# A change to a kernel

A Trainium2 kernel in Tile for eight cores. Each change is traced through the code before it is run; then its result is given, and at the end why.

## The inputs

From the reference program:

~~~python
kernel_name = 'mk_seq_preln_d1_jaxref_r8_2bed22'
~~~

The reference program's inputs, by name, type and shape, before any split over the cores:

~~~text
L0_attn_x: bfloat16 [2, 2048, 128]
L0_attn_in_proj_w: bfloat16 [128, 512]
L0_attn_conv_w: bfloat16 [256, 4]
L0_attn_conv_b: bfloat16 [256]
L0_attn_x_proj_w: bfloat16 [256, 40]
L0_attn_dt_proj_w: bfloat16 [8, 256]
L0_attn_dt_proj_b: bfloat16 [256]
L0_attn_A_log: bfloat16 [256, 16]
L0_attn_D: bfloat16 [256]
L0_attn_out_proj_w: bfloat16 [256, 128]
L0_attn_ln_g: bfloat16 [128]
L0_attn_ln_b: bfloat16 [128]
L0_ffn_centroids: bfloat16 [8, 128]
L0_ffn_gamma: bfloat16 [8, 128]
L0_ffn_beta: bfloat16 [8, 128]
L0_ffn_W1: bfloat16 [8, 512, 128]
L0_ffn_b1: bfloat16 [8, 512]
L0_ffn_W2: bfloat16 [8, 128, 512]
L0_ffn_b2: bfloat16 [8, 128]
~~~

## The kernel

This version passes the check below.

~~~python
from concourse import mybir
import concourse.bass as bass
F32 = mybir.dt.float32
BF = mybir.dt.bfloat16
U32 = mybir.dt.uint32
AF = mybir.ActivationFunctionType
OP = mybir.AluOpType
RG = [list(range(8))]
NCH = 4
TC = 512
TL = 64
PAD = 32
EPS = 1e-5
NEG = -1e30
DLY = 1
LOOK = 4
def input_shard_spec():
    return {
        "L0_attn_dt_proj_w": (None, "core_b"),
        "L0_attn_dt_proj_b": ("core_b",),
        "L0_attn_A_log": ("core_b", "hbm"),
        "L0_attn_D": ("core_b",),
    }
def kernel(tc, ins, outs):
    nc = tc.nc
    V, S, G, PE, SY = nc.vector, nc.scalar, nc.gpsimd, nc.tensor, nc.sync
    I = {k[3:]: v[tuple(slice(None) for _ in v.shape)] for k, v in ins.items()}
    out = outs[0][:, :, :]
    from contextlib import ExitStack
    with ExitStack() as st:
        P = st.enter_context(tc.sbuf_pool(name="const", bufs=1))
        W = st.enter_context(tc.sbuf_pool(name="work", bufs=2))
        DR = st.enter_context(tc.tile_pool(name="dr", bufs=1, space=bass.MemoryType.DRAM))
        PJ = st.enter_context(tc.psum_pool(name="pj", bufs=3))
        YP = st.enter_context(tc.psum_pool(name="yp", bufs=1))
        TR = st.enter_context(tc.psum_pool(name="tr", bufs=1))
        HP = st.enter_context(tc.psum_pool(name="hp", bufs=2))
        MO = st.enter_context(tc.psum_pool(name="mo", bufs=1))
        xb = P.tile([128, PAD + NCH * TC], BF, name="xb")
        w1t = P.tile([128, 8, 512], BF, name="w1t")
        w2t = P.tile([128, 8, 512], BF, name="w2t")
        mb = P.tile([128, 8, 512], BF, name="mb")
        ys = P.tile([128, NCH, 8, TL], BF, name="ys")
        yr = P.tile([128, NCH, 8, TL], BF, name="yr")
        fs_ = P.tile([128, NCH, 128], BF, name="fs_")
        fin = P.tile([128, NCH, 8, 128], BF, name="fin")
        st.enter_context(tc.manual_schedule())
        cc = st.enter_context(tc.collective(replica_groups=RG, shared_outs=[xb[:, PAD:], w1t[:], w2t[:], mb[0:32], yr[:], fin[:]], sems=3 * NCH + 2))
        SX, SW, SYR, SF, SW2 = cc.sems[0:NCH], cc.sems[NCH], cc.sems[NCH + 1:2 * NCH + 1], cc.sems[2 * NCH + 1:3 * NCH + 1], cc.sems[3 * NCH + 1]
        one = P.tile([128, 1], F32, name="one")
        G.memset(one[:], 1.0)
        idf = P.tile([128, 128], F32, name="idf")
        G.memset(idf[:], 1.0)
        G.affine_select(out=idf[:], in_=idf[:], compare_op=OP.is_equal, fill=0.0, base=0,
                        pattern=[[-1, 128]], channel_multiplier=1)
        nh = P.tile([128, 8], F32, name="nh")
        G.memset(nh[:], -0.5)
        iou = P.tile([128, 8], U32, name="iou")
        G.iota(iou[:], pattern=[[1, 8]], base=0, channel_multiplier=0)
        ohT = [P.tile([128, 128], BF, name=f"ohT{k}") for k in range(2)]
        pidg = G.partition_id()
        gb = (pidg >> 1) & 1
        go = 1 - gb
        rowa = P.tile([6, 128], BF, name="rowa")
        G.dma_start(out=rowa[2:4, :], in_=I["attn_conv_b"].rearrange("(b d) -> b d", b=2))
        G.dma_start(out=rowa[4:5, :], in_=I["attn_dt_proj_b"].unsqueeze(0))
        G.dma_start(out=rowa[5:6, :], in_=I["attn_D"].unsqueeze(0))
        x0 = P.tile([128, 2, 4, 128], BF, name="x0")
        xv0 = I["attn_x"].rearrange("b (c p k) d -> b c p k d", c=NCH, k=4)
        SY.dma_start(out=x0[:, 0], in_=xv0[0, 0])
        SY.dma_start(out=x0[:, 1], in_=xv0[1, 0])
        rows = P.tile([10, 128], BF, name="rows")
        alog = P.tile([128, 8], BF, name="alog")
        cwb = P.tile([128, 2, 512], BF, name="cwb")
        dtw = P.tile([8, 128], BF, name="dtw")
        ip = P.tile([128, 2, 2, 128], BF, name="ip")
        wx = P.tile([128, 2, 40], BF, name="wx")
        S.dma_start(out=rowa[0:1, :], in_=I["attn_ln_g"].unsqueeze(0))
        S.dma_start(out=cwb[:].rearrange("p b f -> p (b f)"),
                    in_=I["attn_conv_w"].rearrange("d k -> (d k)").unsqueeze(0).broadcast_to((128, 1024)))
        S.dma_start(out=alog[:], in_=I["attn_A_log"][:, :])
        S.dma_start(out=rowa[1:2, :], in_=I["attn_ln_b"].unsqueeze(0))
        S.activation(one[:], one[:], AF.Sqrt)
        SY.dma_start(out=ip[:].rearrange("p z b d -> p (z b d)"), in_=I["attn_in_proj_w"][:, :])
        SY.dma_start(out=wx[:], in_=I["attn_x_proj_w"].rearrange("(b d) c -> d b c", b=2))
        pid = SY.partition_id()
        xt = P.tile([128, NCH, 128], BF, name="xt")
        xv = I["attn_x"].rearrange("b (c r t) d -> b r t c d", c=NCH, r=8)
        SY.dma_start(out=xt[0:64, :, :], in_=xv[0, bass.ds(pid, 1)].squeeze(0))
        SY.dma_start(out=xt[64:128, :, :], in_=xv[1, bass.ds(pid, 1)].squeeze(0))
        SY.dma_start(out=dtw[:], in_=I["attn_dt_proj_w"][:, :])
        w1r = P.tile([128, 4, 128], BF, name="w1r")
        SY.dma_start(out=w1r[:], in_=I["ffn_W1"][bass.ds(pid, 1)].squeeze(0).rearrange("(k f) d -> f k d", k=4))
        w2r = P.tile([128, 512], BF, name="w2r")
        SY.dma_start(out=w2r[:], in_=I["ffn_W2"][bass.ds(pid, 1)].squeeze(0))
        SY.dma_start(out=rows[0:1, :], in_=I["ffn_gamma"][bass.ds(pid, 1), :])
        SY.dma_start(out=rows[1:2, :], in_=I["ffn_beta"][bass.ds(pid, 1), :])
        SY.dma_start(out=rows[2:10, :], in_=I["ffn_centroids"][:, :])
        b1t = P.tile([32, 512], BF, name="b1t")
        SY.dma_start(out=b1t[:], in_=I["ffn_b1"][bass.ds(pid, 1), :].broadcast_to((32, 512)))
        wo = P.tile([128, 2, 128], BF, name="wo")
        SY.dma_start(out=wo[:], in_=I["attn_out_proj_w"].rearrange("(b d) m -> d b m", b=2))
        b2 = P.tile([128, 128], BF, name="b2")
        wrm = P.tile([128, 512], BF, name="wrm")
        V.memset(wrm[:], 0.0)
        V.memset(b2[:], 0.0)
        SY.dma_start(out=b2[0:8, :], in_=I["ffn_b2"][:, :])
        idb = P.tile([128, 128], BF, name="idb")
        sel = P.tile([16, 8, 128], BF, name="sel")
        avg = P.tile([128, 128], F32, name="avg")
        V.memset(xb[:, 0:PAD], 0.0)
        V.memset(avg[:], 1.0 / 128)
        pidv = V.partition_id()
        va = (pidv >> 2) & 1
        vb = (pidv >> 1) & 1
        vo = 1 - vb
        vh = pidv & 1
        pids = S.partition_id()
        sb = (pids >> 1) & 1
        so = 1 - sb
        sh = pids & 1
        def warm(k):
            for _ in range(k):
                w = PJ.tile([128, 512], F32, name="wps", tag="pj")
                PE.matmul(w[:], wrm[:, 0:128], wrm[:], start=True, stop=True)
        def lnstat(src, name):
            st6 = P.tile([128, 4, 6], F32, name="st" + name)
            mv = P.tile([128, 4, 2], F32, name="mv" + name)
            for c in range(4):
                V.bn_stats(st6[:, c, :], src[:, c, :])
            for c in range(4):
                V.bn_aggr(mv[:, c, :], st6[:, c, :])
            rs = P.tile([128, 2, 4], F32, name="rs" + name)
            V.tensor_scalar(rs[:, 0, :], mv[:, :, 1], 1.0 + EPS, EPS * EPS, OP.mult, OP.add)
            V.tensor_scalar(rs[:, 1, :], mv[:, :, 1], EPS, None, OP.add)
            return mv, rs
        warm(16)
        pa = P.tile([128, 6], F32, name="pa")
        xh = P.tile([128, 4, 128], F32, name="xh")
        x0o = x0[:, bass.ds(va, 1)].squeeze(1)
        mv0, rs0 = lnstat(x0o, "a")
        rq0 = P.tile([128, 2, 4], F32, name="rq0")
        S.activation(rq0[:], rs0[:], AF.Sqrt)
        am = P.tile([128, 8], F32, name="am")
        S.activation(am[:], alog[:], AF.Exp)
        wk = P.tile([128, 2, 4, 128], BF, name="wk")
        for j, v in ((0, gb), (1, go)):
            G.tensor_tensor(wk[:, j, :, :], ip[:, 0, bass.ds(v, 1), :].broadcast_to((128, 4, 128)),
                            cwb[:, bass.ds(v, 1), :].squeeze(1).rearrange("p (d k) -> p k d", k=4), OP.mult)
        for t in ohT:
            G.memset(t[:], 0.0)
        G.memset(mb[64:128].rearrange("p e f -> p (e f)").bitcast(F32), 0.0)
        wxx = P.tile([128, 2, 24], BF, name="wxx")
        for s, v in ((0, sb), (1, so)):
            S.activation(wxx[:, s, 0:8], wx[:, bass.ds(v, 1), 0:8].squeeze(1), AF.Copy)
            S.activation(wxx[:, s, 8:24].rearrange("p (s n) -> p s n", s=2),
                         wx[:, bass.ds(v, 1), 8:40].squeeze(1).rearrange("p (s h n) -> p s h n", s=2, h=2)[:, :, bass.ds(sh, 1), :].squeeze(2), AF.Copy)
        V.tensor_copy(idb[:], idf[:])
        rr0 = P.tile([128, 2, 4], F32, name="rr0")
        V.reciprocal(rr0[:], rq0[:])
        tph = [PJ.tile([128, 2, 128], F32, name="tp", tag="pj") for _ in range(2)]
        for k in range(4):
            V.tensor_scalar(xh[:, k, :], x0o[:, k, :], mv0[:, k, 0:1], rr0[:, 0, k:k + 1], OP.subtract, OP.mult)
            if k == 2:
                pps0 = TR.tile([128, 6], BF, name="pps0", tag="tr")
                PE.transpose(pps0[:], rowa[:], idb[0:6, 0:6])
            PE.transpose(tph[k // 2][:, k % 2, :], xh[:, k, :], idf[:])
        V.tensor_copy(pa[:], pps0[:])
        LNG, LNB, DTB, DD = pa[:, 0:1], pa[:, 1:2], pa[:, 4:5], pa[:, 5:6]
        xb0 = xb[:, PAD:PAD + TC].rearrange("p (t k) -> p k t", k=4)
        for j in range(2):
            V.tensor_scalar(xb0[:, 2 * j:2 * j + 2, :], tph[j][:], LNG, LNB, OP.mult, OP.add)
        wdT = P.tile([8, 2, 128], BF, name="wdT")
        wdp = HP.tile([8, 2, 128], BF, name="wdp", tag="hp")
        for s in range(2):
            PE.transpose(wdp[:, s, :], wxx[:, s, 0:8], idb[:])
        S.activation(wdT[:], wdp[:], AF.Copy)
        wdq = HP.tile([128, 2, 128], F32, name="wdq", tag="hp")
        for s in range(2):
            PE.matmul(wdq[:, s, :], wdT[:, s, :], dtw[:], start=True, stop=True)
        S.activation(one[:], one[:], AF.Silu)
        CB = P.tile([128, 2], F32, name="cb")
        V.tensor_copy(CB[:, 0:1], pa[:, 2:4][:, bass.ds(vb, 1)])
        V.tensor_copy(CB[:, 1:2], pa[:, 2:4][:, bass.ds(vo, 1)])
        mv, rsb = lnstat(xt, "b")
        rr = P.tile([128, 2, 4], F32, name="rr")
        G.tensor_tensor(rr[:, 0, 1:4], rsb[:, 0, 1:4], nh[:, 0:3], OP.pow)
        G.memset(mb[32:64].rearrange("p e f -> p (e f)").bitcast(F32), 0.0)
        wd = P.tile([128, 2, 2, 128], BF, name="wd")
        V.tensor_copy(wd[:, 0], wdq[:])
        V.tensor_tensor(wd[:, 1], wdq[:], wd[:, 0], OP.subtract)
        wz = P.tile([128, 128], BF, name="wz")
        xs = P.tile([128, NCH, 2, 4, TL], BF, name="xs")
        tpx = MO.tile([128, 3, 128], F32, name="tpx", tag="mop")
        def xn_prep():
            for c in range(1, NCH):
                V.tensor_scalar(xh[:, c, :], xt[:, c, :], mv[:, c, 0:1], rr[:, 0, c:c + 1], OP.subtract, OP.mult)
                PE.transpose(tpx[:, c - 1, :], xh[:, c, :], idf[:])
        def xn_send(c):
            src = tpx[:, c - 1, :].rearrange("p (a t) -> p a t", a=2).unsqueeze(2).broadcast_to((128, 2, 4, TL))
            V.tensor_scalar(xs[:, c], src, LNG, LNB, OP.mult, OP.add)
            dst = xb[:, PAD + c * TC:PAD + (c + 1) * TC].rearrange("p (r t) -> p r t", r=8)
            inc = cc.remote_dma_broadcast_einops(dst, xs[:, c].rearrange("p a x t -> p (a x) t"), remote_sem=SX[c],
                                                 rearrange="R p S f -> S p R f")
            cc.wait_inc(SX[c], inc, acquire=[xb[:, PAD + c * TC:PAD + (c + 1) * TC]])
        ddg = P.tile([128, 128], BF, name="ddg")
        dh = P.tile([128, 1], F32, name="dh")
        ic = P.tile([32, 2], F32, name="ic")
        btb = P.tile([128, 32], BF, name="btb")
        cen = P.tile([128, 8], F32, name="cen")
        pc = P.tile([128, 10], F32, name="pc")
        GAM, BET, CEN = pc[:, 0:1], pc[:, 1:2], pc[:, 2:10]
        def diag():
            V.tensor_scalar(dh[:], DD, 0.5, None, OP.mult)
            V.tensor_scalar(ddg[:], idb[:], dh[:], None, OP.mult)
        def late_params():
            pps = TR.tile([128, 10], BF, name="pps", tag="tr")
            PE.transpose(pps[:], rows[:], idb[0:10, 0:10])
            V.tensor_copy(pc[:], pps[:])
            V.tensor_copy(btb[:], pc[:, 1:2].broadcast_to((128, 32)))
        def centroids():
            cm = TR.tile([128, 8], F32, name="cm", tag="tr")
            PE.matmul(cm[:], avg[:], CEN, start=True, stop=True)
            V.tensor_tensor(cen[:], CEN, cm[:], OP.subtract)
        uo = P.tile([128, NCH, TC], BF, name="uo")
        ux = P.tile([128, NCH, TC], BF, name="ux")
        zs = P.tile([128, NCH, TC], F32, name="zs")
        dbc = P.tile([16, NCH, TC], BF, name="dbc")
        de = P.tile([128, NCH, TC], F32, name="de")
        du = P.tile([128, NCH, TC], BF, name="du")
        xv1 = P.tile([128, NCH, 128], F32, name="xv1")
        def conv(c, s, pool=PJ, tag="pj"):
            dst = (uo, ux)[s]
            ps = pool.tile([128, TC], F32, name="ps" if tag == "pj" else tag, tag=tag)
            for k in range(4):
                o = PAD + c * TC - 3 + k
                PE.matmul(ps[:], wk[:, s, k, :], xb[:, o:o + TC], start=(k == 0), stop=(k == 3))
            S.activation(dst[:, c, :], ps[:], AF.Silu, bias=CB[:, s:s + 1])
        def zproj(c):
            ps = PJ.tile([128, TC], F32, name="ps", tag="pj")
            PE.matmul(ps[:], wz[:], xb[:, PAD + c * TC:PAD + (c + 1) * TC], start=True, stop=True)
            S.activation(zs[:, c, :], ps[:], AF.Silu)
        dps = {}
        def dtproj(c):
            ps = PJ.tile([128, TC], F32, name="psd", tag="pj")
            for i, (x, s, j) in enumerate(((uo, 0, 0), (uo, 0, 1), (ux, 1, 0), (ux, 1, 1))):
                PE.matmul(ps[:], wd[:, j, s, :], x[:, c, :], start=(i == 0), stop=(i == 3))
            dps[c] = ps
        xps = {}
        def xproj(c):
            ps = PJ.tile([16, TC], F32, name="psx", tag="pj")
            PE.matmul(ps[:], wxx[:, 0, 8:24], uo[:, c, :], start=True, stop=False)
            PE.matmul(ps[:], wxx[:, 1, 8:24], ux[:, c, :], start=False, stop=True)
            xps[c] = ps
            if c > 1:
                S.activation(dbc[:, c, :], ps[:], AF.Copy)
        def xcopy(c):
            V.tensor_copy(dbc[:, c, :], xps[c][:])
        def softplus(c):
            S.activation(de[:, c, :], dps[c][:], AF.Softplus, bias=DTB)
        def dumul(c):
            (V if c <= 1 else G).tensor_tensor(du[:, c, :], de[:, c, :], uo[:, c, :], OP.mult)
        bc = {}
        scr = {}
        def bstore(c):
            scr[c] = DR.tile([16, TC], BF, name=f"scr{c}")
            SY.dma_start(out=scr[c][:], in_=dbc[:, c, :])
        def bload(c, *parts, after=None):
            for s in parts:
                bc[c, s] = W.tile([128, 4, TC], BF, name=f"bc{s}")
                ld = SY.dma_start(out=bc[c, s][:], in_=scr[c][s * 4:s * 4 + 4, :].unsqueeze(0).broadcast_to((128, 4, TC)))
                if after is not None:
                    tc.add_manual_dep(ld.ins, after.ins.name, mybir.DependencyInfo(mybir.DependencyClass.Sync, mybir.DependencyReason.DATA),
                                      reason="keeps the DMA queues free for the exchange")
        das, hh, yps = {}, {}, {}
        def expo(c, n):
            da = W.tile([128, TC], F32, name="da", bufs=8)
            S.activation(da[:], de[:, c, :], AF.Exp, scale=am[:, n:n + 1])
            das[c, n] = da
        bps = {}
        def bsel(n):
            bps[n] = HP.tile([128, TC], F32, name="bp", tag="hp")
            PE.matmul(bps[n][:], sel[:, n, :], dbc[:, 0, :], start=True, stop=True)
        dbs = {}
        def dbu(c, n):
            db = W.tile([128, TC], BF, name="db", bufs=4)
            V.tensor_tensor(db[:], du[:, c, :], bps[n][:] if c == 0 and n < 4 else bc[c, n // 4][:, n % 4, :], OP.mult)
            dbs[c, n] = db
        def scan(c, n):
            h = W.tile([128, TC], BF, name="h", bufs=12)
            init = 0.0 if c == 0 else hh[c - 1, n][:, TC - 1:TC]
            si[c, n] = V.tensor_tensor_scan(h[:], das[c, n][:], dbs[c, n][:], init, OP.mult, OP.add)
            hh[c, n] = h
            if c > 0 or n > 1:
                qmul(c, n)
        def qmul(c, n):
            q = W.tile([128, TC], BF, name="q", bufs=8)
            (V if c == NCH - 1 and n == 7 else G).tensor_tensor(q[:], hh[c, n][:], bc[c, 2 + n // 4][:, n % 4, :], OP.mult)
            qs[c, n] = q
        qs, si = {}, {}
        def acc(i):
            c, n = i // 8, i % 8
            if n == 0:
                yps[c] = YP.tile([128, TC], F32, name="yp")
                PE.matmul(yps[c][:], ddg[:], uo[:, c, :], start=True, stop=False)
            PE.matmul(yps[c][:], idb[:], qs[c, n][:], start=False, stop=(n == 7))
        def yout(c):
            V.tensor_tensor(ys[:, c].rearrange("p s t -> p (s t)"), yps[c][:], zs[:, c, :], OP.mult)
            inc = cc.remote_dma_broadcast_einops(yr[:, c], ys[:, c], remote_sem=SYR[c], rearrange="R p S f -> S p R f")
            cc.wait_inc(SYR[c], inc, acquire=[yr[:, c]])
        m = {}
        def moe_steps(c):
            d = m[c] = {}
            t = lambda name, sh, dt=F32: d.setdefault(name, W.tile(sh, dt, name=name))
            tail = c == NCH - 1
            def po():
                d["po"] = TR.tile([128, 128], F32, name="po", tag="tr")
                for a in range(2):
                    for k in range(4):
                        PE.matmul(d["po"][a * 64:(a + 1) * 64, :], yr[:, c, 4 * a + k, :], wo[:, k // 2, :], start=(k == 0), stop=(k == 3))
            def x1():
                V.tensor_tensor(t("x1", [128, 128])[:], d["po"][:], xv1[:, c, :], OP.add)
                tp = TR.tile([128, 128], F32, name="tpf", tag="tr")
                PE.transpose(tp[:], d["x1"][:], idf[:])
                S.activation(t("xT", [128, 128])[:], tp[:], AF.Copy)
                if not tail:
                    score()
            def score():
                d["sc"] = TR.tile([128, 8], F32, name="sc", tag="tr")
                PE.matmul(d["sc"][:], d["xT"][:], cen[:], start=True, stop=True)
            def stats():
                V.bn_stats(t("s6", [128, 6])[:], d["x1"][:])
            def var():
                V.bn_aggr(t("m2", [128, 2])[:], d["s6"][:])
                r2, m2 = t("r2", [128, 2]), d["m2"]
                V.tensor_scalar(r2[:, 0:1], m2[:, 1:2], 1.0 + EPS, EPS * EPS, OP.mult, OP.add)
                V.tensor_scalar(r2[:, 1:2], m2[:, 1:2], EPS, None, OP.add)
                G.tensor_tensor(t("r3", [128, 2])[:], r2[:], nh[:, 0:2], OP.pow)
            def norm():
                x1, m2, r3 = d["x1"], d["m2"], d["r3"]
                V.tensor_scalar(t("fb", [128, 128], BF)[:], x1[:], m2[:, 0:1], r3[:, 0:1], OP.subtract, OP.mult)
                fbp = PJ.tile([128, 128], BF, name="fbp", tag="pj")
                PE.transpose(fbp[:], d["fb"][:], idb[:])
                S.activation(t("fbT", [128, 128], BF)[:], fbp[:], AF.Copy)
                t("hd", [128, 32, 128], BF)
            def resid():
                x1, m2, r3 = d["x1"], d["m2"], d["r3"]
                G.tensor_scalar(t("f", [128, 128])[:], x1[:], m2[:, 0:1], r3[:, 1:2], OP.subtract, OP.mult)
                G.tensor_tensor(x1[:], x1[:], d["f"][:], OP.add)
            def top():
                if tail:
                    d["scs"] = d["sc"]
                else:
                    V.tensor_copy(t("scs", [128, 8])[:], d["sc"][:])
                V.max(t("mx", [128, 8])[:], d["scs"][:])
            def gate():
                V.tensor_scalar(t("al", [128, 1])[:], d["mx"][:, 0:1], d["r3"][:, 1:2], None, OP.mult)
                S.activation(d["al"][:], d["al"][:], AF.Exp, scale=-1.0)
            def onehot():
                V.max_index(t("ix", [128, 8], U32)[:], d["mx"][:], d["scs"][:])
                V.tensor_tensor(t("oh", [128, 8], BF)[:], iou[:], d["ix"][:, 0:1].broadcast_to((128, 8)), OP.is_equal)
                ohp = PJ.tile([8, 128], BF, name="ohp", tag="pj")
                PE.transpose(ohp[:], d["oh"][:], idb[:])
                S.activation(ohT[c % 2][0:8, :], ohp[:], AF.Copy)
            def gate0():
                V.tensor_scalar(d["al"][:], d["al"][:], 1.0, None, OP.add)
            def gate1():
                V.reciprocal(d["al"][:], d["al"][:])
            e = lambda *ks: (lambda: [m5(c, k) for k in ks])
            out = lambda: m6(c)
            d["e"] = e
            if tail:
                p = m[c - 1]["e"]
                return {0: [po, x1, p(6), score, stats, var, p(7), top, onehot, norm, resid, gate, p(8), lambda: m6(c - 1),
                            e(0), gate0, gate1, e(1, 2, 3, 4, 5, 6, 7, 8), out]}
            if c == NCH - 2:
                return {6: [po], 7: [x1, stats], 8: [var], 9: [top], 10: [norm, onehot], 11: [e(0), resid], 12: [e(1)], 13: [gate, e(2)],
                        14: [e(3)], 16: [e(4), gate0, gate1, e(5)]}
            if c == 1:
                return {8: [po], 9: [x1, stats], 10: [var], 11: [top], 12: [norm, onehot], 13: [gate, resid, e(0)], 14: [e(1)], 15: [e(2)], 16: [e(3)],
                        17: [e(4)], 18: [gate0, e(5)], 19: [gate1, e(6)], 20: [e(7)], 21: [e(8)], 24: [out]}
            return {8: [po], 9: [x1, stats], 10: [var], 11: [top], 12: [norm, onehot], 13: [gate, resid], 14: [e(0)], 15: [e(1)], 16: [e(2)],
                    17: [e(3)], 19: [gate0, e(4)], 20: [e(5)], 21: [gate1], 22: [e(6)], 23: [e(7)], 24: [e(8)], 27: [out]}
        def m5(c, e):
            d = m[c]
            if e < 8:
                hp = HP.tile([128, 4, 128], F32, name="hp", tag="hp")
                for k in range(4):
                    PE.matmul(hp[:, k, :], w1t[:, e, k * 128:(k + 1) * 128], d["fbT"][:], start=True, stop=False)
                    PE.matmul(hp[:, k, :], mb[:, e, k * 128:(k + 1) * 128], ohT[c % 2][:], start=False, stop=True)
                if c == NCH - 1 and e % 2 or c == NCH - 2 and e == 5:
                    V.tensor_scalar(d["hd"][:, e * 4:e * 4 + 4, :], hp[:], 0.0, None, OP.max)
                else:
                    S.activation(d["hd"][:, e * 4:e * 4 + 4, :], hp[:], AF.Relu)
            if e == 0:
                d["mo"] = MO.tile([128, 128], F32, name="mop", tag="mop")
                PE.matmul(d["mo"][:], ohT[c % 2][:], b2[:], start=True, stop=False)
            else:
                for j in range(4 * (e - 1), 4 * e):
                    PE.matmul(d["mo"][:], d["hd"][:, j, :], w2t[:, e - 1, (j % 4) * 128:(j % 4 + 1) * 128],
                              start=False, stop=(j == 31))
        ov = out.rearrange("b (c r t) d -> c b t r d", c=NCH, r=8)
        def m6(c):
            d = m[c]
            V.scalar_tensor_tensor(fs_[:, c, :], d["mo"][:], d["al"][:], d["x1"][:], OP.mult, OP.add)
            inc = cc.remote_dma_broadcast_einops(fin[:, c], fs_[:, c], remote_sem=SF[c], repeat="R p f -> S p R f")
            cc.wait_inc(SF[c], inc, acquire=[fin[:, c]])
            for b in range(2):
                (SY, S)[b if c == NCH - 1 else 0].dma_start(out=ov[c, b], in_=fin[b * 64:(b + 1) * 64, c])
        wn = P.tile([128, 1024], BF, name="wn")
        wr = P.tile([128, 512], BF, name="wr")
        bm = P.tile([32, 512], BF, name="bm")
        t1s = []
        def weights0():
            t1 = TR.tile([128, 1024], BF, name="t1", tag="tr")
            for k in range(4):
                PE.transpose(t1[:, k * 128:(k + 1) * 128], w1r[:, k, :], idb[:])
                PE.transpose(t1[:, 512 + k * 128:512 + (k + 1) * 128], w2r[:, k * 128:(k + 1) * 128], idb[:])
            t1s.append(t1)
        def weights():
            t1, = t1s
            V.tensor_copy(wr[:], t1[:, 0:512])
            V.tensor_copy(wn[:, 512:1024], t1[:, 512:1024])
            V.tensor_scalar(wn[:, 0:512], wr[:], GAM, None, OP.mult)
        def bias():
            bp = TR.tile([32, 512], F32, name="bp1", tag="tr")
            PE.matmul(bp[:], btb[:], wr[:], start=True, stop=False)
            PE.matmul(bp[:], idb[0:32, 0:32], b1t[:], start=False, stop=True)
            bps[-1] = bp
        def bias1():
            bp = bps[-1]
            V.memset(ic[:], 0.0)
            V.tensor_copy(ic[:, 0:1], idf[0:32, bass.ds(pidv, 1)])
            V.tensor_scalar(ic[0:8, 1:2], ic[0:8, 0:1], 1.0, -NEG, OP.subtract, OP.mult)
            V.tensor_scalar(bm[:], bp[:], ic[:, 0:1], ic[:, 1:2], OP.mult, OP.add)
        def w1_send():
            inc = cc.remote_dma_broadcast_einops(w1t[:], wn[:, 0:512], remote_sem=SW, repeat="R p f -> S p R f")
            cc.wait_inc(SW, inc, acquire=[w1t[:]])
        def w2_send():
            inc = cc.remote_dma_broadcast_einops(w2t[:], wn[:, 512:1024], remote_sem=SW2, repeat="R p f -> S p R f")
            inc += cc.remote_dma_broadcast_einops(mb[0:32], bm[:], remote_sem=SW2, repeat="R p f -> S p R f")
            cc.wait_inc(SW2, inc, acquire=[w2t[:], mb[0:32]])
        def xres(c):
            G.tensor_scalar(xv1[:, c, :], xt[:, c, :], mv[:, c, 0:1], rr[:, 1, c:c + 1], OP.subtract, OP.mult)
            G.tensor_tensor(xv1[:, c, :], xv1[:, c, :], xt[:, c, :], OP.add)
        conv(0, 0)
        conv(0, 1)
        S.activation(one[:], one[:], AF.Softplus)
        V.tensor_scalar(am[:], am[:], -1.0, None, OP.mult)
        V.tensor_copy(wz[:], ip[:, 1, bass.ds(vb, 1), :].squeeze(1))
        V.tensor_copy(sel[:, 0:4], idb[0:16, 0:4].unsqueeze(2).broadcast_to((16, 4, 128)))
        late_params()
        dtproj(0)
        xn_prep()
        xproj(0)
        xn_send(1)
        V.tensor_copy(dbc[:, 0, :], xps[0][:])
        weights0()
        bstore(0)
        bsel(0)
        bsel(1)
        softplus(0)
        dumul(0)
        dbu(0, 0)
        xn_send(2)
        xn_send(3)
        bload(0, 2, 1)
        for n in range(8):
            expo(0, n)
        block = [lambda: (bsel(2), conv(1, 0), conv(1, 1), zproj(0), weights(), bsel(3), conv(2, 0, MO, "mop"), bload(0, 3), qmul(0, 0)),
                 lambda: (conv(2, 1), xproj(1), bias(), conv(3, 0, HP, "hp"), qmul(0, 1), diag()),
                 lambda: (xcopy(1), bstore(1), bload(1, 0, 2, 1, 3), zproj(1), conv(3, 1, HP, "hp")),
                 lambda: (zproj(2), zproj(3), bias1()), lambda: (centroids(), dtproj(1), warm(1)),
                 lambda: (softplus(1), dtproj(2), dumul(1)),
                 lambda: (softplus(2), dtproj(3), softplus(3), [expo(1, k) for k in range(LOOK)], [acc(k) for k in range(5)], warm(2)),
                 lambda: (acc(5), acc(6), warm(2), w1_send())]
        steps = {}
        def moe(slot):
            for p in range(NCH):
                if p in steps:
                    for f in steps[p].get(slot - 16 * (p + 1), ()):
                        f()
        for c in range(NCH):
            if c > 0:
                steps[c - 1] = moe_steps(c - 1)
            for n in range(8):
                i = c * 8 + n
                last = c == 0 and n == 7
                if i + 1 < NCH * 8 and not last:
                    dbu((i + 1) // 8, (i + 1) % 8)
                if c == 3 and n == 1:
                    yout(2)
                moe(2 * i)
                scan(c, n)
                if n == 1 and 0 < c < 3:
                    yout(c - 1)
                    if c == 1:
                        w2_send()
                if c == 0:
                    block[n]()
                    if n == 2:
                        G.tensor_tensor(rr[:, 1, :], rsb[:, 1, :], nh[:, 0:4], OP.pow)
                else:
                    acc(i - DLY)
                    warm(((3, 3, 3, 3, 3, 3, 3, 0), (0, 0, 0, 0, 2, 3, 0, 0), (0, 0, 0, 2, 2, 0, 0, 0))[c - 1][n])
                    if n == 0:
                        xres(c - 1)
                    if n == 3 and c < 3:
                        dumul(c + 1)
                    if i + LOOK < NCH * 8:
                        expo((i + LOOK) // 8, (i + LOOK) % 8)
                    if n == 2 and c < 3:
                        xproj(c + 1)
                        bstore(c + 1)
                    if 3 <= n < 7 and c + 1 < NCH:
                        bload(c + 1, (0, 2, 1, 3)[n - 3], after=si[c, n])
                if last:
                    dbu(1, 0)
                moe(2 * i + 1)
        xres(NCH - 1)
        acc(NCH * 8 - 1)
        yout(NCH - 1)
        moe(2 * NCH * 8)
        for f in moe_steps(NCH - 1)[0]:
            f()
~~~

## The check

Each version is built for the chip and then run in the instruction-level simulator with its race detector on. The run must end, and the outputs must be finite and agree with the reference within bounds. A version can fail by a data race, a semaphore race, a deadlock, NaN or inf, wrong values, a read of memory that it has not written, or a refusal by the build. The simulator fills memory that was never written with NaN and refuses most reads of bytes that still belong to an earlier tile. Tile gives a tile its slot at its first write; tiles of one tag take their slots in the order in which the code first writes them, while other ready work may be reordered; a deadlock over slots is found when the kernel is built.

## Change 1, to the kernel above

~~~diff
--- before.py
+++ after.py
@@ -55,16 +55,19 @@
                         pattern=[[-1, 128]], channel_multiplier=1)
         nh = P.tile([128, 8], F32, name="nh")
         G.memset(nh[:], -0.5)
+        neg = P.tile([128, 1], F32, name="neg")
+        G.memset(neg[:], -1.0)
         iou = P.tile([128, 8], U32, name="iou")
         G.iota(iou[:], pattern=[[1, 8]], base=0, channel_multiplier=0)
         ohT = [P.tile([128, 128], BF, name=f"ohT{k}") for k in range(2)]
         pidg = G.partition_id()
         gb = (pidg >> 1) & 1
         go = 1 - gb
-        rowa = P.tile([6, 128], BF, name="rowa")
-        G.dma_start(out=rowa[2:4, :], in_=I["attn_conv_b"].rearrange("(b d) -> b d", b=2))
-        G.dma_start(out=rowa[4:5, :], in_=I["attn_dt_proj_b"].unsqueeze(0))
-        G.dma_start(out=rowa[5:6, :], in_=I["attn_D"].unsqueeze(0))
+        rowa = P.tile([2, 128], BF, name="rowa")
+        rowb = P.tile([4, 128], BF, name="rowb")
+        G.dma_start(out=rowb[0:2, :], in_=I["attn_conv_b"].rearrange("(b d) -> b d", b=2))
+        G.dma_start(out=rowb[2:3, :], in_=I["attn_dt_proj_b"].unsqueeze(0))
+        G.dma_start(out=rowb[3:4, :], in_=I["attn_D"].unsqueeze(0))
         x0 = P.tile([128, 2, 4, 128], BF, name="x0")
         xv0 = I["attn_x"].rearrange("b (c p k) d -> b c p k d", c=NCH, k=4)
         SY.dma_start(out=x0[:, 0], in_=xv0[0, 0])
@@ -76,10 +79,10 @@
         ip = P.tile([128, 2, 2, 128], BF, name="ip")
         wx = P.tile([128, 2, 40], BF, name="wx")
         S.dma_start(out=rowa[0:1, :], in_=I["attn_ln_g"].unsqueeze(0))
+        S.dma_start(out=rowa[1:2, :], in_=I["attn_ln_b"].unsqueeze(0))
         S.dma_start(out=cwb[:].rearrange("p b f -> p (b f)"),
                     in_=I["attn_conv_w"].rearrange("d k -> (d k)").unsqueeze(0).broadcast_to((128, 1024)))
         S.dma_start(out=alog[:], in_=I["attn_A_log"][:, :])
-        S.dma_start(out=rowa[1:2, :], in_=I["attn_ln_b"].unsqueeze(0))
         S.activation(one[:], one[:], AF.Sqrt)
         SY.dma_start(out=ip[:].rearrange("p z b d -> p (z b d)"), in_=I["attn_in_proj_w"][:, :])
         SY.dma_start(out=wx[:], in_=I["attn_x_proj_w"].rearrange("(b d) c -> d b c", b=2))
@@ -161,11 +164,11 @@
         tph = [PJ.tile([128, 2, 128], F32, name="tp", tag="pj") for _ in range(2)]
         for k in range(4):
             V.tensor_scalar(xh[:, k, :], x0o[:, k, :], mv0[:, k, 0:1], rr0[:, 0, k:k + 1], OP.subtract, OP.mult)
-            if k == 2:
-                pps0 = TR.tile([128, 6], BF, name="pps0", tag="tr")
-                PE.transpose(pps0[:], rowa[:], idb[0:6, 0:6])
+            if k == 1:
+                pps0 = TR.tile([128, 2], BF, name="pps0", tag="tr")
+                PE.transpose(pps0[:], rowa[:], idb[0:2, 0:2])
             PE.transpose(tph[k // 2][:, k % 2, :], xh[:, k, :], idf[:])
-        V.tensor_copy(pa[:], pps0[:])
+        V.tensor_copy(pa[:, 0:2], pps0[:])
         LNG, LNB, DTB, DD = pa[:, 0:1], pa[:, 1:2], pa[:, 4:5], pa[:, 5:6]
         xb0 = xb[:, PAD:PAD + TC].rearrange("p (t k) -> p k t", k=4)
         for j in range(2):
@@ -179,6 +182,9 @@
         for s in range(2):
             PE.matmul(wdq[:, s, :], wdT[:, s, :], dtw[:], start=True, stop=True)
         S.activation(one[:], one[:], AF.Silu)
+        pps1 = TR.tile([128, 4], BF, name="pps1", tag="tr")
+        PE.transpose(pps1[:], rowb[:], idb[0:4, 0:4])
+        V.tensor_copy(pa[:, 2:6], pps1[:])
         CB = P.tile([128, 2], F32, name="cb")
         V.tensor_copy(CB[:, 0:1], pa[:, 2:4][:, bass.ds(vb, 1)])
         V.tensor_copy(CB[:, 1:2], pa[:, 2:4][:, bass.ds(vo, 1)])
@@ -191,14 +197,16 @@
         V.tensor_tensor(wd[:, 1], wdq[:], wd[:, 0], OP.subtract)
         wz = P.tile([128, 128], BF, name="wz")
         xs = P.tile([128, NCH, 2, 4, TL], BF, name="xs")
+        xa = P.tile([128, NCH, 128], BF, name="xa")
         tpx = MO.tile([128, 3, 128], F32, name="tpx", tag="mop")
         def xn_prep():
             for c in range(1, NCH):
                 V.tensor_scalar(xh[:, c, :], xt[:, c, :], mv[:, c, 0:1], rr[:, 0, c:c + 1], OP.subtract, OP.mult)
                 PE.transpose(tpx[:, c - 1, :], xh[:, c, :], idf[:])
         def xn_send(c):
-            src = tpx[:, c - 1, :].rearrange("p (a t) -> p a t", a=2).unsqueeze(2).broadcast_to((128, 2, 4, TL))
-            V.tensor_scalar(xs[:, c], src, LNG, LNB, OP.mult, OP.add)
+            src = xa[:, c, :].rearrange("p (a t) -> p a t", a=2).unsqueeze(2).broadcast_to((128, 2, 4, TL))
+            V.tensor_scalar(xa[:, c], tpx[:, c - 1, :], LNG, LNB, OP.mult, OP.add)
+            G.tensor_copy(xs[:, c], src)
             dst = xb[:, PAD + c * TC:PAD + (c + 1) * TC].rearrange("p (r t) -> p r t", r=8)
             inc = cc.remote_dma_broadcast_einops(dst, xs[:, c].rearrange("p a x t -> p (a x) t"), remote_sem=SX[c],
                                                  rearrange="R p S f -> S p R f")
@@ -252,10 +260,8 @@
             PE.matmul(ps[:], wxx[:, 0, 8:24], uo[:, c, :], start=True, stop=False)
             PE.matmul(ps[:], wxx[:, 1, 8:24], ux[:, c, :], start=False, stop=True)
             xps[c] = ps
-            if c > 1:
+            if c > 0:
                 S.activation(dbc[:, c, :], ps[:], AF.Copy)
-        def xcopy(c):
-            V.tensor_copy(dbc[:, c, :], xps[c][:])
         def softplus(c):
             S.activation(de[:, c, :], dps[c][:], AF.Softplus, bias=DTB)
         def dumul(c):
@@ -282,9 +288,11 @@
             bps[n] = HP.tile([128, TC], F32, name="bp", tag="hp")
             PE.matmul(bps[n][:], sel[:, n, :], dbc[:, 0, :], start=True, stop=True)
         dbs = {}
-        def dbu(c, n):
-            db = W.tile([128, TC], BF, name="db", bufs=4)
-            V.tensor_tensor(db[:], du[:, c, :], bps[n][:] if c == 0 and n < 4 else bc[c, n // 4][:, n % 4, :], OP.mult)
+        def dbu(c, n, eng=V):
+            if (c, n) in dbs:
+                return
+            db = W.tile([128, TC], BF, name="db", bufs=4) if eng is V else W.tile([128, TC], BF, name="dbg")
+            eng.tensor_tensor(db[:], du[:, c, :], bps[n][:] if c == 0 and n < 4 else bc[c, n // 4][:, n % 4, :], OP.mult)
             dbs[c, n] = db
         def scan(c, n):
             h = W.tile([128, TC], BF, name="h", bufs=12)
@@ -345,8 +353,10 @@
                 t("hd", [128, 32, 128], BF)
             def resid():
                 x1, m2, r3 = d["x1"], d["m2"], d["r3"]
-                G.tensor_scalar(t("f", [128, 128])[:], x1[:], m2[:, 0:1], r3[:, 1:2], OP.subtract, OP.mult)
-                G.tensor_tensor(x1[:], x1[:], d["f"][:], OP.add)
+                f = t("f", [128, 2])
+                G.tensor_scalar(f[:, 0:1], r3[:, 1:2], 1.0, None, OP.add)
+                G.tensor_scalar(f[:, 1:2], m2[:, 0:1], r3[:, 1:2], -1.0, OP.mult, OP.mult)
+                S.activation(x1[:], x1[:], AF.Identity, scale=f[:, 0:1], bias=f[:, 1:2])
             def top():
                 if tail:
                     d["scs"] = d["sc"]
@@ -354,7 +364,7 @@
                     V.tensor_copy(t("scs", [128, 8])[:], d["sc"][:])
                 V.max(t("mx", [128, 8])[:], d["scs"][:])
             def gate():
-                V.tensor_scalar(t("al", [128, 1])[:], d["mx"][:, 0:1], d["r3"][:, 1:2], None, OP.mult)
+                G.tensor_scalar(t("al", [128, 1])[:], d["mx"][:, 0:1], d["r3"][:, 1:2], None, OP.mult)
                 S.activation(d["al"][:], d["al"][:], AF.Exp, scale=-1.0)
             def onehot():
                 V.max_index(t("ix", [128, 8], U32)[:], d["mx"][:], d["scs"][:])
@@ -363,9 +373,9 @@
                 PE.transpose(ohp[:], d["oh"][:], idb[:])
                 S.activation(ohT[c % 2][0:8, :], ohp[:], AF.Copy)
             def gate0():
-                V.tensor_scalar(d["al"][:], d["al"][:], 1.0, None, OP.add)
+                G.tensor_scalar(d["al"][:], d["al"][:], 1.0, None, OP.add)
             def gate1():
-                V.reciprocal(d["al"][:], d["al"][:])
+                G.tensor_tensor(d["al"][:], d["al"][:], neg[:], OP.pow)
             e = lambda *ks: (lambda: [m5(c, k) for k in ks])
             out = lambda: m6(c)
             d["e"] = e
@@ -377,7 +387,7 @@
                 return {6: [po], 7: [x1, stats], 8: [var], 9: [top], 10: [norm, onehot], 11: [e(0), resid], 12: [e(1)], 13: [gate, e(2)],
                         14: [e(3)], 16: [e(4), gate0, gate1, e(5)]}
             if c == 1:
-                return {8: [po], 9: [x1, stats], 10: [var], 11: [top], 12: [norm, onehot], 13: [gate, resid, e(0)], 14: [e(1)], 15: [e(2)], 16: [e(3)],
+                return {9: [po], 10: [x1, stats], 11: [var, top], 12: [norm, onehot], 13: [gate, resid, e(0)], 14: [e(1)], 15: [e(2)], 16: [e(3)],
                         17: [e(4)], 18: [gate0, e(5)], 19: [gate1, e(6)], 20: [e(7)], 21: [e(8)], 24: [out]}
             return {8: [po], 9: [x1, stats], 10: [var], 11: [top], 12: [norm, onehot], 13: [gate, resid], 14: [e(0)], 15: [e(1)], 16: [e(2)],
                     17: [e(3)], 19: [gate0, e(4)], 20: [e(5)], 21: [gate1], 22: [e(6)], 23: [e(7)], 24: [e(8)], 27: [out]}
@@ -420,7 +430,7 @@
         def weights():
             t1, = t1s
             V.tensor_copy(wr[:], t1[:, 0:512])
-            V.tensor_copy(wn[:, 512:1024], t1[:, 512:1024])
+            S.activation(wn[:, 512:1024], t1[:, 512:1024], AF.Copy)
             V.tensor_scalar(wn[:, 0:512], wr[:], GAM, None, OP.mult)
         def bias():
             bp = TR.tile([32, 512], F32, name="bp1", tag="tr")
@@ -432,7 +442,7 @@
             V.memset(ic[:], 0.0)
             V.tensor_copy(ic[:, 0:1], idf[0:32, bass.ds(pidv, 1)])
             V.tensor_scalar(ic[0:8, 1:2], ic[0:8, 0:1], 1.0, -NEG, OP.subtract, OP.mult)
-            V.tensor_scalar(bm[:], bp[:], ic[:, 0:1], ic[:, 1:2], OP.mult, OP.add)
+            S.activation(bm[:], bp[:], AF.Identity, scale=ic[:, 0:1], bias=ic[:, 1:2])
         def w1_send():
             inc = cc.remote_dma_broadcast_einops(w1t[:], wn[:, 0:512], remote_sem=SW, repeat="R p f -> S p R f")
             cc.wait_inc(SW, inc, acquire=[w1t[:]])
@@ -440,9 +450,14 @@
             inc = cc.remote_dma_broadcast_einops(w2t[:], wn[:, 512:1024], remote_sem=SW2, repeat="R p f -> S p R f")
             inc += cc.remote_dma_broadcast_einops(mb[0:32], bm[:], remote_sem=SW2, repeat="R p f -> S p R f")
             cc.wait_inc(SW2, inc, acquire=[w2t[:], mb[0:32]])
+        def xscale():
+            G.tensor_tensor(rr[:, 1, :], rsb[:, 1, :], nh[:, 0:4], OP.pow)
+            G.tensor_tensor(xsc[:, 1, :], mv[:, :, 0], rr[:, 1, :], OP.mult)
+            G.tensor_scalar(xsc[:, 1, :], xsc[:, 1, :], -1.0, None, OP.mult)
+            G.tensor_scalar(xsc[:, 0, :], rr[:, 1, :], 1.0, None, OP.add)
+        xsc = P.tile([128, 2, 4], F32, name="xsc")
         def xres(c):
-            G.tensor_scalar(xv1[:, c, :], xt[:, c, :], mv[:, c, 0:1], rr[:, 1, c:c + 1], OP.subtract, OP.mult)
-            G.tensor_tensor(xv1[:, c, :], xv1[:, c, :], xt[:, c, :], OP.add)
+            S.activation(xv1[:, c, :], xt[:, c, :], AF.Identity, scale=xsc[:, 0, c:c + 1], bias=xsc[:, 1, c:c + 1])
         conv(0, 0)
         conv(0, 1)
         S.activation(one[:], one[:], AF.Softplus)
@@ -469,11 +484,11 @@
             expo(0, n)
         block = [lambda: (bsel(2), conv(1, 0), conv(1, 1), zproj(0), weights(), bsel(3), conv(2, 0, MO, "mop"), bload(0, 3), qmul(0, 0)),
                  lambda: (conv(2, 1), xproj(1), bias(), conv(3, 0, HP, "hp"), qmul(0, 1), diag()),
-                 lambda: (xcopy(1), bstore(1), bload(1, 0, 2, 1, 3), zproj(1), conv(3, 1, HP, "hp")),
-                 lambda: (zproj(2), zproj(3), bias1()), lambda: (centroids(), dtproj(1), warm(1)),
+                 lambda: (bstore(1), bload(1, 0, 2, 1, 3), zproj(1), conv(3, 1, HP, "hp")),
+                 lambda: (zproj(2), zproj(3)), lambda: (centroids(), dtproj(1), warm(1)),
                  lambda: (softplus(1), dtproj(2), dumul(1)),
                  lambda: (softplus(2), dtproj(3), softplus(3), [expo(1, k) for k in range(LOOK)], [acc(k) for k in range(5)], warm(2)),
-                 lambda: (acc(5), acc(6), warm(2), w1_send())]
+                 lambda: (acc(5), acc(6), warm(2), bias1(), w1_send())]
         steps = {}
         def moe(slot):
             for p in range(NCH):
@@ -499,12 +514,14 @@
                 if c == 0:
                     block[n]()
                     if n == 2:
-                        G.tensor_tensor(rr[:, 1, :], rsb[:, 1, :], nh[:, 0:4], OP.pow)
+                        xscale()
                 else:
                     acc(i - DLY)
                     warm(((3, 3, 3, 3, 3, 3, 3, 0), (0, 0, 0, 0, 2, 3, 0, 0), (0, 0, 0, 2, 2, 0, 0, 0))[c - 1][n])
                     if n == 0:
                         xres(c - 1)
+                    if n == 2:
+                        dbu(c, 6, G)
                     if n == 3 and c < 3:
                         dumul(c + 1)
                     if i + LOOK < NCH * 8:
~~~

### Trace

1. The hunks, in order:
   - New `neg` [128,1] F32, filled with -1.0 on GpSimd.
   - `rowa` shrinks to 2 rows. New `rowb` (4 rows) takes the conv bias, dt bias and D. The `attn_ln_b` load moves earlier on S.
   - `pps0` becomes [128,2] at k == 1. New `pps1` [128,4], tag "tr", fills `pa[:, 2:6]`.
   - New `xa`. `xn_send` writes it on V, and GpSimd expands it into `xs`.
   - `xcopy` is gone; S makes `dbc` for c > 0.
   - `dbu` gains an engine and a "dbg" tile.
   - `resid`, `gate`, `gate0` and `gate1` change engine. `f` becomes [128,2].
   - The c == 1 MoE slots shift from 8..11 to 9..11.
   - `weights` and `bias1` use S for one operation each.
   - New `xscale` and `xsc`; `xres` moves to S.
   - `bias1()` moves from `block[3]` to `block[7]`.
   - `dbu(c, 6, G)` is added at n == 2.

2. Are the parameter columns still right? `pa` was columns 0,1 for ln g/b, 2,3 conv, 4 dt, 5 D. `rowb[0:2]`, `[2:3]`, `[3:4]` land at `pa[:, 2:6]` as 2,3,4,5. `CB` reads `pa[:, 2:4]` after that copy, and `DTB` and `DD` are used later still. `LNG` and `LNB` need only `pa[:, 0:2]`. The transposes have 2 and 4 bf16 columns, even counts from an aligned start, so the paired-word write in the Trainium skill's PSUM page puts each in its place. Columns agree.

3. Is "tr" free for `pps1`? TR has `bufs=1`. `pps0` has its last reader, the V copy, before `pps1`. `pps1` is read by V at once. Next come `pps` in `late_params`, then `t1` in `weights0`, whose readers are in `weights()` at `block[0]`. The S read of `t1` is traced there too, before `bias()` in `block[1]` writes `bp1`. This part of the chain is in order.

4. `xn_send`: V reads `tpx` (PSUM) and writes `xa` (SBUF); GpSimd reads `xa` only and writes `xs`, so it never touches PSUM. `xa[:, c]` is [128,128], as is `tpx[:, c - 1, :]`. The remote send reads `xs[:, c]`, whose writer is now GpSimd, a tracked access. The old readers of `tpx` shrink in shape only. Legal.

5. `xproj(1)`: S copies `ps` to `dbc[:, 1, :]`, and `bstore(1)` in `block[2]` reads it. `xproj(1)` is in `block[1]`, so the writer precedes. No caller of `xcopy` remains in `block`.

6. `dbu(c, 6, G)` for c = 1, 2, 3 at n = 2: does `bc[c, 1]` exist? For c = 1 `bload(1, 0, 2, 1, 3)` is in `block[2]`. For c = 2, part 1 is loaded at c = 1, n = 5. For c = 3 likewise at c = 2, n = 5. `du[:, c]` is made by `dumul(c)` at n = 3 of the round before, or in `block[5]` for c = 1. At n = 5 the ordinary `dbu(c, 6)` returns early because the key is in `dbs`. `scan(c, 6)` finds it. "dbg" has 2 buffers and one tile per round, each read by its scan. For c > 0 the operand is `bc`, in SBUF, which GpSimd may read.

7. Arithmetic of the residuals: x + (x - m)r = x(1 + r) - m r. `f[:, 0:1]` is r + 1 and `f[:, 1:2]` is m·r·(-1). `xsc[:, 0]` and `xsc[:, 1]` match the same form. `xscale()` runs at c = 0, n = 2, and `xres(0)` at c = 1, n = 0. `xsc` is defined before either call. `gate1` raises 1 + exp(...) to -1, the reciprocal. Values hold.

8. MoE c == 1: `x1` in slot 10 allocates `sc` through `score()`; slot 11 has `var` then `top`, which reads `sc`. `r3` comes from `var`, before `norm` in slot 12. The order po, tpf, sc on "tr" keeps each reader before the next writer.

9. `bias1` remains. In `block[1]`, `bias()` writes `bp = TR.tile([32, 512], F32, name="bp1", tag="tr")` and stores it as `bps[-1]`. Its only reader was V in `bias1()` at `block[3]`; it is now `S.activation(bm[:], bp[:], AF.Identity, ...)` in `block[7]`. Does another "tr" tile get written between them? `block[4]` is `(centroids(), dtproj(1), warm(1))`, and `centroids()` has `cm = TR.tile([128, 8], F32, name="cm", tag="tr")` followed by `PE.matmul(cm[:], avg[:], CEN, ...)`. So the sequence on the one slot is:
   - `block[1]`: first write of `bp1`.
   - `block[4]`: first write of `cm`.
   - `block[7]`: last read of `bp1`.

   Before the change the middle and last were the other way round.

10. Could `cm` take another slot? TR has one buffer, and both tiles have tag "tr". `sc`, `po` and `tpf` use the same tag. The PSUM banks are 3 + 1 + 1 + 2 + 1 = 8, so there is no ninth bank either. `cm`'s matmul must therefore wait until `bp1` is released, and the release depends on all its accessors, the S read of `block[7]` included.

11. Could that S read happen early? The kernel enters `tc.manual_schedule()`, so each engine keeps the written order. On PE, `dtproj(1)` is behind the `cm` matmul. On S, `softplus(1)` in `block[5]` reads `dps[1]`, the output of that `dtproj(1)`, and stands in front of the `bm` activation. So: `cm` matmul waits for the `bm` activation; the `bm` activation waits behind `softplus(1)`; `softplus(1)` waits for `dtproj(1)`; `dtproj(1)` waits behind the `cm` matmul. The cycle is closed.

12. A second cycle runs over V: `V.tensor_tensor(cen[:], CEN, cm[:], ...)` in `block[4]` precedes `V.memset(ic[:], 0.0)` in `block[7]`, and the `bm` activation needs `ic`. So the `bm` read waits on `cen`, which waits on `cm`, which waits on the release of `bp1`. Neither cycle depends on timing or core number.

13. Might it show as stale bytes or a race instead? The second tile gets its slot only at its first write, and that is held until the release, so `cm` never overwrites `bp1` while its reader is pending. The slot dependency itself is unsatisfiable, which the build finds. The `w2_send()` read of `bm` at c = 1 would have been in order, but is not reached.

14. Weighing: the parameter split, the `xa` expansion, the GpSimd products and the residual forms close. The moved `bias1()` leaves `bp1` live across the first write of `cm` in a one-buffer tag, and this is certain on every schedule. The forecast is a deadlock over the "tr" slot, found when the kernel is built.

Verdict before the run: it deadlocks (chance of passing: 3 in 100).

### Result

The version deadlocked.

~~~text
concourse.bass_interp.DeadlockException: Deadlock detected!
Tile cm_528 (needed by I-529, InstMatmult from kernel.py::231) is waiting for a slot of tag 'tr' of pool 'tr' (bufs=1); all of that tag's slots are held by bp1_468.
If the tiles on a line above must be live at the same time, raise bufs= for their tag or give some of them another tag.
Core 0, ins I-530, InstTensorTensor from kernel.py::232 deadlocked waiting for instruction I-529, InstMatmult from kernel.py::231 to complete in instruction I-530
Core 0, ins I-532, InstMatmult from kernel.py::255 deadlocked waiting for instruction I-529, InstMatmult from kernel.py::231 to start in instruction I-532
Core 0, ins I-533, InstMatmult from kernel.py::255 deadlocked waiting for instruction I-532, InstMatmult from kernel.py::255 to start in instruction I-533
Core 0, ins I-534, InstMatmult from kernel.py::255 deadlocked waiting for instruction I-533, InstMatmult from kernel.py::255 to start in instruction I-534
Core 0, ins I-537, InstMatmult from kernel.py::128 deadlocked waiting for instruction I-532, InstMatmult from kernel.py::255 to start in instruction I-537
Core 0, ins I-537, InstMatmult from kernel.py::128 deadlocked waiting for instruction I-535, InstMatmult from kernel.py::255 to start in instruction I-537
Core 0, ins I-539, InstTensorTensor from kernel.py::295 deadlocked waiting for instruction I-530, InstTensorTensor from kernel.py::232 to start in instruction I-539
Core 0, ins I-541, InstTensorScalarPtr from kernel.py::300 deadlocked waiting for instruction I-539, InstTensorTensor from kernel.py::295 to start in instruction I-541
Core 0, ins I-543, InstTensorTensor from kernel.py::306 deadlocked waiting for instruction I-541, InstTensorScalarPtr from /
~~~

## Trying a fix

Step 9 of the trace found this fault: cm_528, needed by I-529, is the `cm` of `centroids()` in `block[4]`, and bp1_468 is the bias tile whose reader `bias1()` moved to `block[7]`. Moving `centroids()` behind it restores the slot order and keeps that move.

~~~diff
--- before.py
+++ after.py
@@ -486,8 +486,8 @@
                  lambda: (conv(2, 1), xproj(1), bias(), conv(3, 0, HP, "hp"), qmul(0, 1), diag()),
                  lambda: (bstore(1), bload(1, 0, 2, 1, 3), zproj(1), conv(3, 1, HP, "hp")),
-                 lambda: (zproj(2), zproj(3)), lambda: (centroids(), dtproj(1), warm(1)),
+                 lambda: (zproj(2), zproj(3)), lambda: (dtproj(1), warm(1)),
                  lambda: (softplus(1), dtproj(2), dumul(1)),
                  lambda: (softplus(2), dtproj(3), softplus(3), [expo(1, k) for k in range(LOOK)], [acc(k) for k in range(5)], warm(2)),
-                 lambda: (acc(5), acc(6), warm(2), bias1(), w1_send())]
+                 lambda: (acc(5), acc(6), warm(2), bias1(), centroids(), w1_send())]
         steps = {}
         def moe(slot):
~~~

No "tr" tile is now written between `bias()` and the S read of `bp1`, and `dtproj(1)` no longer stands behind `cm`. The first reader of `cen` is `score()` of chunk 0, in slot 25, after `block[7]`, whose slot is 14. The patch adds no tile. What remains is a second fault hidden by the build failure: the GpSimd products and sends have not yet run. Passing is likelier than not. Chance of passing: 85 in 100.

The patched version passed the check.

The run confirms that the slot order closes and that the change's other hunks pass beside it; no run tested those hunks alone, and the patched version was not run on a chip. The patch cures the fault and keeps `bias1()` in `block[7]`. It gives up the early `cen`: the `cm` matmul now waits for the S read of `bp1`, with the `cen` subtraction and `dbu(1, 0)` behind it on V. No second fault hidden by the build failure showed in this run. Giving `cm` another tag, as the message offers, was not tried; raising `bufs` for "tr" would need a ninth PSUM bank.

## Why change 1 failed

By the stated check, a tile gets its slot at its first write, tiles of one tag are first written in code order, and a deadlock over slots is found at the build. With `bufs=1`, the last read of a "tr" tile must therefore not depend on the next tile's first write. Before the change, `bias1()` in `block[3]` read `bp1` ahead of `centroids()` in `block[4]`.

On a chip. The build stops while the instructions are being ordered, so no program exists and nothing reaches a chip.

The trace in hindsight. The forecast was right. Step 9 decided it by listing the order on the one slot, and steps 11 and 12 close the cycle. The message bears out the wait of `cm` and the waits of the V subtraction and the `dtproj(1)` matmuls behind it; the S link through `softplus(1)` rests on the code, not on the printed lines. The bank count of step 10 holds. The patched version, which keeps the other edits of the change, passed, so the doubts weighed in steps 2 to 8 brought no failure in the simulator.

To carry over. When a call that holds the last read of a one-buffer tag's tile is moved later under a manual schedule, list every first write of that tag between the tile's write and the new place of the read, and check that the read does not depend, through data or engine order, on any of them.
